# A change to a kernel

A Trainium2 kernel in raw Bass. Each change is traced through the code before it is run; then its result is given, and at the end why.

## The inputs

From the reference program:

~~~python
kernel_name = 'mk_audio_tower_d1_tok_audfeat512_r4_f1a555'
~~~

The reference program's inputs, by name, type and shape:

~~~text
x: float32 [64, 375, 128]
L0_tok_weight: float32 [128, 384]
L0_tok_bias: float32 [128]
L0_attn_Wk: float32 [128, 128]
L0_attn_bk: float32 [128]
L0_attn_Wq: float32 [128, 128]
L0_attn_bq: float32 [128]
L0_attn_Wv: float32 [128, 128]
L0_attn_bv: float32 [128]
L0_attn_Wp: float32 [128, 128]
L0_attn_bp: float32 [128]
L0_ffn_gate_w: float32 [8, 128]
L0_ffn_gate_b: float32 [8]
L0_ffn_sw1: float32 [2, 512, 128]
L0_ffn_sb1: float32 [2, 512]
L0_ffn_sw2: float32 [2, 128, 512]
L0_ffn_sb2: float32 [2, 128]
L0_ffn_rw1: float32 [8, 512, 128]
L0_ffn_rb1: float32 [8, 512]
L0_ffn_rw2: float32 [8, 128, 512]
L0_ffn_rb2: float32 [8, 128]
~~~

## The kernel

This version passes the check below. Parts that the changes do not touch are left out, as marked.

~~~python
from contextlib import ExitStack
import concourse.bass as bass
from concourse import mybir
F32 = mybir.dt.float32
F16 = mybir.dt.float16
BF16 = mybir.dt.bfloat16
I32 = mybir.dt.int32
ALU = mybir.AluOpType
ACT = mybir.ActivationFunctionType
X = mybir.AxisListType.X
ABSMAX = bass.bass_isa.ReduceOp.max
P = 128
B = 64
T = 125
CTX = 3
D = 128
E = 8
NS = 2
NE = E + NS
F = 512
FC = F // P
TOP = 2
EPS = 1e-5
GROUP = 4
NG = B // GROUP
GT = GROUP * T
TILE = 256
SUB = TILE // P
PART_GROUPS = (7, 9)
PART_B = [n * GROUP for n in PART_GROUPS]
PART_TILES = [(n * T * TOP + E * (TILE - 1)) // TILE for n in PART_B]
PART_TILES = [n + n % 2 for n in PART_TILES]
MAXB = max(PART_B)
PTILES = max(PART_TILES)
NTILES = sum(PART_TILES)
SLOTS = NTILES * TILE
MAXT = -(-MAXB * T // TILE)
SJ = B // 2
SJA = 4
WCOLS = NE * F
WGROUPS = 8
WSTEP = WCOLS // WGROUPS
TOPBITS = 0x7F800000
SCATTERS_PER_STEP = 1
ZROWS = 2
EXP_LN_TABLE = 6
GELU_TABLE = 10
LIFT = 2.0 ** 14
LEAST = 2.0 ** -40
def build(nc, d, out):
    x_tok = nc.dram_tensor("x_tok", [B * T, 2 * D], F16).ap()
    x_slots = nc.dram_tensor("x_slots", [SLOTS, 2 * D], F16).ap()
    y_slots = nc.dram_tensor("y_slots", [SLOTS, D], F32).ap()
    with ExitStack() as ctx:
        def sb(name, shape, dt):
            return ctx.enter_context(nc.sbuf_tensor(name, shape, dt))
        def psum(name, shape, dt):
            return ctx.enter_context(nc.psum_tensor(name, shape, dt))
        def sem(name):
            return ctx.enter_context(nc.semaphore(name))
# ... lines 61 to 65 left out
        v_ps, wp_ps = q_ps, qs_ps
        s_ps, t1_ps = xp_ps[:, 0, :], xp_ps[:, 1, :]
        lg_ps = t1_ps
        t2_ps, h_ps = y_ps[:, 0, :], y_ps[:, 1, :]
        pv_ps = t2_ps
        def rank_banks(h):
            n = PART_B[h] * E
            return (t2_ps[0:T, 0:n], t2_ps[0:T, n:2 * n] if h == 0 else h_ps[0:T, 0:n])
        wt = sb("wt", [P, CTX, D], F32)
        wmat = sb("wmat", [P, 6, D], F32)
        rope = sb("rope", [P, 4, T], F32)
        colb = sb("colb", [P, 4], F32)
        rowb = sb("rowb", [P, 5, D], F32)
        gateb = sb("gateb", [P, E], F32)
        ident = sb("ident", [P, P], F32)
        identh = sb("identh", [P, P], F16)
        maskl = sb("maskl", [P, 2, P], BF16)
        tri = sb("tri", [P, 2, P], BF16)
# ... lines 84 to 87 left out
        gatew = sb("gatew", [P, E], F32)
        b1 = sb("b1", [P, NE * FC], F32)
# ... lines 90 to 93 left out
        w32 = sb("w32", [P, 2, WCOLS], F32)
        whi = sb("whi", [P, 2, WCOLS], F16)
        wlo = sb("wlo", [P, 2, WCOLS], F16)
        gsplit = sb("gsplit", [P, 2, E], F16)
        mx = sb("mx", [P, 4], F32)
        mxall = sb("mxall", [P, 4], F32)
        pw = sb("pw", [P, 4], F32)
        up = sb("up", [P, 4], F32)
        down = sb("down", [P, 4], F32)
        yscale = sb("yscale", [P, 1], F32)
        flow = sb("flow", [P, 16 * 512], F32)
        taken = [0]
        def carve(n):
            taken[0] += n
            assert taken[0] <= 16 * 512
            return flow[:, taken[0] - n:taken[0]]
        x_in = carve(CTX * GT).rearrange("p (c n) -> p c n", c=CTX)
        h_all = sb("h_all", [P, B, D], F32)
# ... lines 112 to 116 left out
        ln_t = carve(GT)
        rparts = carve(4 * GT).rearrange("p (a n) -> p a n", a=4)
        q_t = carve(GT)
        k_t = carve(GT)
        v_tok = carve(GROUP * D).rearrange("p (b n) -> p b n", b=GROUP)
        sp = carve(GT)
        wei = carve(GT)
# ... lines 124 to 162 left out
        srow = sb("srow", [P, 2, 2 * D], F16)
        sidx = sb("sidx", [P, 2, TOP], I32)
        gidx = sb("gidx", [P, 2, GROUP, TOP], I32)
        s_setup = sem("setup_loaded")
        s_w32 = sem("weights_loaded")
        s_const = sem("consts_set")
        s_zero = sem("slots_zeroed")
        s_mx = sem("maxima_taken")
        s_mxall = sem("maxima_joined")
        s_scale = sem("scales_chain")
        s_gs = sem("gate_split")
        s_x = sem("x_loaded")
        s_h_mm = sem("h_products")
        s_h = sem("h_stored")
        s_st1a, s_st1, s_ve1, s_rs1, s_ln = (sem(n) for n in ("ln1_stats", "ln1_moments", "ln1_var_eps", "ln1_rstd", "ln1_done"))
        s_t1, s_lnt = sem("ln1_transposed"), sem("ln1_t_stored")
        s_qk, s_rp, s_rope = sem("qk_products"), sem("rope_parts"), sem("rope_done")
        s_v_mm, s_v = sem("v_products"), sem("v_stored")
        s_s, s_abs, s_exp, s_lnp, s_wei = (sem(n) for n in ("scores", "score_abs", "score_exp", "score_log", "weights_done"))
        s_pv, s_att, s_wp, s_hb, s_h2 = (sem(n) for n in ("pv_products", "att_stored", "wp_products", "h_plus_bp", "h2_done"))
        s_st2a, s_st2, s_ve2, s_rs2, s_xn = (sem(n) for n in ("ln2_stats", "ln2_moments", "ln2_var_eps", "ln2_rstd", "ln2_done"))
        s_xhi, s_xlo, s_xtok, s_hb2 = (sem(n) for n in ("x_high", "x_low", "x_tok_stored", "h2_plus_b2"))
        s_t2, s_xt, s_lg_mm, s_lg = (sem(n) for n in ("x_transposed", "x_t_stored", "gate_products", "logits_stored"))
        s_whi, s_wlo = sem("w_high"), sem("w_low")
# ... lines 187 to 199 left out
        s_y_mm, s_ysh = sem("unit_outputs"), sem("shared_added")
# ... lines 201 to 206 left out
        def done(eng, s, n, step=1):
            if isinstance(n, int):
                if n > 0:
                    eng.wait_ge(s, n * step)
            else:
                eng.wait_ge(s, n * step if step != 1 else n)
        def done_apart(eng, s, n, step=1):
            if isinstance(n, int):
                done(eng, s, n, step)
            else:
                value = eng.to_reg(n * step if step != 1 else n)
                eng.wait_ge(s_const, 1)
                eng.wait_ge(s, value)
        def upto(n):
            return min(n, NG) if isinstance(n, int) else n
        def pipeline(eng, stages, midway):
            stages = [(s[0], s[1], s[2] if len(s) > 2 else range(NG)) for s in stages]
            first = min(r.start - lag for _, lag, r in stages)
            last = max(r.stop - 1 - lag for _, lag, r in stages)
            lo = max(-lag for _, lag, _ in stages) + 1
            hi = min(NG - lag for _, lag, _ in stages)
            mid = PART_GROUPS[0] + 1
            def step(i, where):
                for stage, lag, r in stages:
                    if where + lag in r:
                        stage(i + lag)
            for i in range(first, lo):
                step(i, i)
            with eng.Fori(lo, mid - 1) as i:
                step(i, lo)
            step(mid - 1, mid - 1)
            midway()
            with eng.Fori(mid, hi) as i:
                step(i, mid)
            for i in range(hi, last + 1):
                step(i, i)
        N_SETUP = 15
        segments = [("shared", SJA, 0), ("routed", NTILES // 2, 0), ("shared", SJ - SJA, SJA)]
        def run_units(eng, step, unroll=1):
            starts = [sum(pairs for _, pairs, _ in segments[:m]) for m in range(len(segments))]
            total = starts[-1] + segments[-1][1]
            def at(p):
                def pair(k):
                    for (kind, pairs, first), start in zip(segments, starts):
                        if start <= p + k < start + pairs:
                            return kind, p + k - start + first
                    return None, 0
                return pair
            def step_in_loop(kind, i, c, local):
                step(i * unroll + c, lambda k: (kind, i * unroll + (local + k)), i, c)
            p = -2
            for (kind, pairs, first), start in zip(segments, starts):
                while p < start + 2:
                    step(p, at(p), 0, p)
                    p += 1
                turns = (pairs - 4) // unroll
                if turns > 0:
                    with eng.Fori(0, turns) as i:
                        for c in range(start + 2, start + 2 + unroll):
                            step_in_loop(kind, i, c, c - start + first)
                    p += turns * unroll
            while p < total:
                step(p, at(p), 0, p)
                p += 1
        def experts_of(engine, n, lo, hi):
            _, values = nc.values_load_multi_w_load_instructions(
                tile_ex[0:1, bass.ds(n + 2, 1), lo:hi].rearrange("p n k -> p (n k)"), engines=[engine],
                min_val=0, max_val=E - 1,
                skip_runtime_bounds_check_because="a count of passed boundaries between E experts is at most E - 1")
            return values
        @block.sync
        def _(sp_eng):
            eng = sp_eng
            loads = [(wt[:], d["wt"]), (rowb[:], d["rowb"]), (ident[:], d["ident"]), (wmat[:], d["wmat"]),
                     (rope[:], d["rope"]), (colb[:], d["colb"]), (maskl[:], d["maskl"]), (identh[:], d["identh"]),
                     (gateb[:], d["gateb"]), (gatew[:], d["gatew"]), (tri[:], d["tri"]),
                     (counts_const[:], d["counts"]), (b1[:, 0:E * FC], d["rb1"]), (b1[:, E * FC:], d["sb1"]),
                     (b2[:], d["rb2"])]
            assert len(loads) == N_SETUP
            x_d = d["x"]
            def load_x(g):
                done(eng, s_h_mm, g)
                eng.dma_start(x_in, x_d[:, :, bass.ds(g * GT, GT)]).then_inc(s_x, 16)
            def store_x_tok(g):
                done_apart(eng, s_xlo, g + 1)
                eng.dma_start(x_tok[bass.ds(g * GT, GT), :].rearrange("(b t) n -> t b n", t=T),
                              xsplit[0:T].rearrange("p b h n -> p b (h n)")).then_inc(s_xtok, 16)
            for n, (dst, src) in enumerate(loads):
                eng.dma_start(dst, src).then_inc(s_setup, 16)
                if n == 1:
                    load_x(0)
            eng.dma_start(w32[:, 0, 0:E * F], d["rw1"]).then_inc(s_w32, 16)
            eng.dma_start(w32[:, 0, E * F:], d["sw1"]).then_inc(s_w32, 16)
            eng.dma_start(w32[:, 1, 0:E * F], d["rw2"]).then_inc(s_w32, 16)
            eng.dma_start(w32[:, 1, E * F:], d["sw2"]).then_inc(s_w32, 16)
            eng.wait_ge(s_const, 3)
            rows = SLOTS // P // ZROWS
            eng.dma_start(x_slots.rearrange("(p a r) n -> p a (r n)", p=P, a=rows),
# ... lines 305 to 311 left out
            def load_rows(dst, h):
                eng.wait_ge(s_xtok, 16 * sum(PART_GROUPS[:h + 1]))
                b = sum(PART_B[:h])
                eng.dma_start(dst[0:T], x_tok[b * T:(b + PART_B[h]) * T, :].rearrange("(b t) n -> t b n", t=T)
                              ).then_inc(s_rows[h], 16)
# ... lines 317 to 326 left out
            def wait_scattered(h):
                for par in range(2):
                    eng.wait_ge(s_scat[par], 16 * TOP * sum(PART_B[:h + 1]) // 2)
            def load_tile(n, par):
                done_apart(eng, s_xp[par], n)
                eng.dma_start(xr_in[:, par], x_slots[bass.ds((n * 2 + par) * TILE, TILE), :]
                              .rearrange("(s p) n -> p s n", p=P)).then_inc(s_xr[par], 16)
            def store_tile(n, par):
                done_apart(eng, s_yr[par], n + 1)
                eng.dma_start(y_slots[bass.ds((n * 2 + par) * TILE, TILE), :]
                              .rearrange("(s p) n -> p s n", p=P), y_out[:, par]).then_inc(s_yst[par], 16)
# ... lines 338 to 362 left out
        def _(pool):
            eng = pool
            nc.gpsimd.memset(epsc[:, 0], EPS)
            nc.gpsimd.memset(epsc[:, 1], -0.5)
            nc.gpsimd.memset(ones64[:], 1.0).then_inc(s_const, 1)
            nc.gpsimd.memset(zeros[:], 0.0).then_inc(s_const, 2)
            eng.wait_ge(s_const, 3)
            eng.wait_ge(s_mx, 4)
            nc.gpsimd.partition_all_reduce(mxall[:], mx[:], P, ABSMAX).then_inc(s_mxall, 1)
            def rstd1(g):
                done(eng, s_st1, g + 1)
                nc.gpsimd.tensor_tensor(ve1[0:T], mv1[0:T, :, 1], epsc[0:T, 0], ALU.add).then_inc(s_ve1, 1)
                done(eng, s_ve1, g + 1)
                nc.gpsimd.tensor_tensor(rs1[0:T], ve1[0:T], epsc[0:T, 1], ALU.pow).then_inc(s_rs1, 1)
            def add_bp(g):
                done(eng, s_ln, g + 1)
                hg = h_all[0:T, bass.ds(g * GROUP, GROUP), :]
                nc.gpsimd.tensor_tensor(hg, hg, rowb[0:T, 2:3, :].to_broadcast([T, GROUP, D]), ALU.add).then_inc(s_hb, 1)
            def rope_add(g):
                done(eng, s_s, g)
                done(eng, s_rp, g + 1)
                nc.gpsimd.tensor_tensor(q_t, rparts[:, 0], rparts[:, 1], ALU.add)
                nc.gpsimd.tensor_tensor(k_t, rparts[:, 2], rparts[:, 3], ALU.add).then_inc(s_rope, 1)
            def rstd2(g):
                done(eng, s_st2, g + 1)
                nc.gpsimd.tensor_tensor(ve2[0:T], mv2[0:T, :, 1], epsc[0:T, 0], ALU.add).then_inc(s_ve2, 1)
                done(eng, s_ve2, g + 1)
                nc.gpsimd.tensor_tensor(rs2[0:T], ve2[0:T], epsc[0:T, 1], ALU.pow).then_inc(s_rs2, 1)
            def add_b2(g):
                done(eng, s_xn, g + 1)
                hg = h_all[0:T, bass.ds(g * GROUP, GROUP), :]
                nc.gpsimd.tensor_tensor(hg, hg, rowb[0:T, 3:4, :].to_broadcast([T, GROUP, D]), ALU.add).then_inc(s_hb2, 1)
            def scatter(n, part=0):
                rows, b0 = ((rows_a, 0), (rows_b, PART_B[0]))[part]
                for par in range(2):
                    done_apart(eng, s_scat[par], n, 16 * TOP)
                    nc.gpsimd.tensor_copy(sidx[0:T, par], pos[0:T, bass.ds(n * 2 + par, 1), :].rearrange("p b k -> p (b k)")).then_inc(s_stage, 1)
                    nc.gpsimd.tensor_copy(srow[0:T, par].bitcast(F32), rows[0:T, bass.ds(n * 2 + (par - b0), 1), :].rearrange("p b n -> p (b n)").bitcast(F32)).then_inc(s_stage, 1)
                for par in range(2):
                    done_apart(eng, s_stage, n * 2 + (par + 1), 2)
                    for k in range(TOP):
                        nc.gpsimd.indirect_dma_start(
                            x_slots, bass.IndirectOffsetOnAxis(ap=sidx[0:T, par, k:k + 1], axis=0),
                            srow[0:T, par], None).then_inc(s_scat[par], 16)
            def gather(n, par):
                done_apart(eng, s_gat[par], n, 16 * GROUP * TOP)
# ... lines 409 to 417 left out
            def start_scatter():
                eng.wait_ge(s_routed, 1)
                eng.wait_ge(s_zero, 16)
                eng.wait_ge(s_rows[0], 16)
                scatter(0)
            per_step = SCATTERS_PER_STEP
            steps = range(PART_GROUPS[0] + 1, NG + 1)
            def scatter_some(i):
                for m in range(per_step):
                    scatter((i - steps.start) * per_step + (1 + m))
            pipeline(eng, [(rstd2, -1), (rstd1, 2), (add_b2, -1), (rope_add, 1), (add_bp, 2), (scatter_some, 0, steps)], start_scatter)
            with eng.Fori(1 + len(steps) * per_step, PART_B[0] // 2) as n:
                scatter(n)
            eng.wait_ge(s_routed, 2)
            eng.wait_ge(s_rows[1], 16)
            with eng.Fori(PART_B[0] // 2, B // 2) as n:
                scatter(n, 1)
            for par in range(2):
                eng.wait_ge(s_yst[par], 16 * NTILES // 2)
            for par in range(2):
                gather(0, par)
# ... lines 439 to 441 left out
        @block.tensor
        def _(pe):
            eng = pe
            def h_mm(g):
                done(eng, s_h, g)
                done(eng, s_x, g + 1, 16)
                for b in range(GROUP):
                    for c in range(CTX):
                        last = nc.tensor.matmul(h_ps[0:T, b * D:(b + 1) * D], x_in[:, c, b * T:(b + 1) * T], wt[:, c, :],
                                                start=(c == 0), stop=(c == CTX - 1))
                last.then_inc(s_h_mm, 1)
            def t1(g):
                done(eng, s_lg, g - 2)
                done(eng, s_lnt, g)
                done(eng, s_ln, g + 1)
                for b in range(GROUP):
                    last = nc.tensor.transpose(t1_ps[:, b * T:(b + 1) * T], ln[0:T, b, :], ident[0:T, 0:T])
                last.then_inc(s_t1, 1)
            def qk(g):
                done(eng, s_v, g)
                done(eng, s_h2, g - 1)
                done(eng, s_rp, g)
                done(eng, s_lnt, g + 1)
                for n, dst in enumerate((q_ps, qs_ps, k_ps, ks_ps)):
                    last = nc.tensor.matmul(dst[:, 0:GT], wmat[:, n, :], ln_t, start=True, stop=True)
                last.then_inc(s_qk, 1)
            def v_mm(g):
                done(eng, s_rp, g + 1)
                for b in range(GROUP):
                    last = nc.tensor.matmul(v_ps[0:T, b * D:(b + 1) * D], ln_t[:, b * T:(b + 1) * T], wmat[:, 4, :],
                                            start=True, stop=True)
                last.then_inc(s_v_mm, 1)
            def s_mm(g):
                done(eng, s_wei, g)
                done(eng, s_rope, g + 1)
                nc.tensor.matmul(s_ps[0:T, 0:GT], maskl[0:T, 0, 0:T],
                                 maskl[0:T, 1:2, 0:T].to_broadcast([T, GROUP, T]), start=True, stop=False)
                for b in range(GROUP):
                    c = slice(b * T, (b + 1) * T)
                    last = nc.tensor.matmul(s_ps[0:T, c], q_t[:, c], k_t[:, c], start=False, stop=(b == GROUP - 1))
                last.then_inc(s_s, 1)
            def pv(g):
# ... lines 484 to 486 left out
                for b in range(GROUP):
                    c = slice(b * T, (b + 1) * T)
                    last = nc.tensor.matmul(pv_ps[:, c], v_tok[0:T, b, :], wei[0:T, c], start=True, stop=True)
                last.then_inc(s_pv, 1)
            def wp(g):
                done(eng, s_rp, upto(g + 2))
                done(eng, s_att, g + 1)
                for b in range(GROUP):
                    last = nc.tensor.matmul(wp_ps[0:T, b * D:(b + 1) * D], att_t[:, b * T:(b + 1) * T], wmat[:, 5, :],
                                            start=True, stop=True)
                last.then_inc(s_wp, 1)
            t2_h = t2_ps.bitcast(F16)
            def t2(g):
                done(eng, s_att, upto(g + 2))
                done(eng, s_xlo, g + 1)
                for h in range(2):
                    for b in range(GROUP):
                        c = h * 512 + b * P
                        last = nc.tensor.transpose(t2_h[:, c:c + T], xsplit[0:T, b, h, :], identh[0:T, 0:T])
                last.then_inc(s_t2, 1)
# ... lines 507 to 518 left out
            def ranks(h):
                eng.wait_ge(s_chosen, h + 1)
                eng.wait_ge(s_xt, sum(PART_GROUPS[:h + 1]))
                if h == 1:
                    eng.wait_ge(s_h, NG)
                for n, dst in enumerate(rank_banks(h)):
                    last = nc.tensor.matmul(dst, tri[0:T, n, 0:T], chosen[0:T, 0:PART_B[h] * E], start=True, stop=True)
                last.then_inc(s_rank, 1)
                eng.wait_ge(s_rank_read, h + 1)
            eng.wait_ge(s_setup, 16 * N_SETUP)
            pipeline(eng, [(s_mm, 0), (t1, 1), (qk, 1), (pv, 0), (h_mm, 3), (t2, -1), (v_mm, 1), (wp, 0), (lg, -1)], lambda: ranks(0))
            ranks(1)
            w8 = [w[:, :, :].bitcast(mybir.dt.uint8) for w in (whi, wlo)]
            def part(w, k, col, f):
                return w8[w][:, k, bass.ds(col * 2 + f * 2 * P, 2 * P)].bitcast(F16)
# ... lines 534 to 563 left out
            def up_step(u, kind, n, par, expert):
                if kind == "shared":
                    cols = bass.ds(n * 2 * T, 2 * T)
                    unit_up(u, par, xt_all[:, 0, cols], xt_all[:, 1, cols], 2 * T, (E + par) * F)
                if kind == "routed":
                    done(eng, s_xrt[par], n + 1)
                    unit_up(u, par, xr_t[:, par, 0], xr_t[:, par, 1], TILE, expert * F)
            def addresses(kind, k, expert):
                if kind == "routed":
                    for f in range(FC):
                        for w in range(2):
                            pe.lower_ap(part(w, k, expert * F, f))
# ... lines 576 to 610 left out
        def _(act):
            eng = act
            def load_table(table):
                eng.add_instruction(mybir.InstLoadActFuncSet(
                    name=nc.get_next_instruction_name(), engine=mybir.EngineType.Activation, act_func_set_id=table))
            def softplus_abs(g):
                done(eng, s_s, g + 1)
                nc.scalar.activation(sp[0:T], s_ps[0:T, 0:GT], ACT.Abs).then_inc(s_abs, 1)
            def softplus_log(g):
                done(eng, s_abs, g + 1)
                nc.scalar.activation(sp[0:T], sp[0:T], ACT.Exp, scale=-1.0).then_inc(s_exp, 1)
                done(eng, s_exp, g + 1)
                nc.scalar.activation(sp[0:T], sp[0:T], ACT.Ln, bias=1.0).then_inc(s_lnp, 1)
            def ln_t_out(g):
                done(eng, s_v_mm, g)
                done(eng, s_t1, g + 1)
                nc.scalar.activation(ln_t, t1_ps[:, 0:GT], ACT.Copy).then_inc(s_lnt, 1)
            def att_out(g):
                done(eng, s_wp, g)
                done(eng, s_pv, g + 1)
                nc.scalar.activation(att_t, pv_ps[:, 0:GT], ACT.Copy).then_inc(s_att, 1)
            def x_t_out(g):
                done_apart(eng, s_t2, g + 1)
                nc.scalar.activation(
                    xt_all[:, :, bass.ds(g * GT, GT)].rearrange("p h (b t) -> p h b t", b=GROUP),
                    t2_ps.bitcast(F16).rearrange("p (h b t) -> p h b t", h=2, b=GROUP)[:, :, :, 0:T], ACT.Copy).then_inc(s_xt, 1)
            def logits_out(g):
                done_apart(eng, s_lg_mm, g + 1)
                nc.scalar.activation(logits[0:T, bass.ds(g * GROUP, GROUP), :],
                                     lg_ps[0:T, 0:GROUP * E].rearrange("p (b e) -> p b e", e=E), ACT.Copy,
                                     scale=down[0:T, 3:4]).then_inc(s_lg, 1)
            def w_high(g):
                if isinstance(g, int) and g == 0:
                    eng.wait_ge(s_gs, 2)
                for n, scale in ((0, up[:, 0:1]), (1, up[:, 2:3])):
                    c = bass.ds(g * WSTEP, WSTEP)
                    last = nc.scalar.activation(whi[:, n, c], w32[:, n, c], ACT.Copy, scale=scale)
                last.then_inc(s_whi, 1)
            def router_exp(h):
                eng.wait_ge(s_centred, h + 1)
                b, n = sum(PART_B[:h]), PART_B[h]
                nc.scalar.activation(ra_all[0:T, 0:n * E].rearrange("p (b e) -> p b e", e=E), logits[0:T, b:b + n], ACT.Exp).then_inc(s_rexp, 1)
            load_table(EXP_LN_TABLE)
            pipeline(eng, [(softplus_abs, 0), (ln_t_out, 1), (softplus_log, 0), (w_high, 0, range(WGROUPS)), (att_out, 0), (x_t_out, -1), (logits_out, -1)],
                     lambda: router_exp(0))
            router_exp(1)
            def gelu(u, par, n, col):
                done_apart(eng, s_hlo, u - 1)
                for f in range(FC):
                    if f % 2 == 0:
                        done_apart(eng, s_pre[f // 2], u + 1)
                    last = nc.scalar.activation(gel[:, par, f * TILE:f * TILE + n],
                                                pre_ps[:, par, f // 2, (f % 2) * TILE:(f % 2) * TILE + n], ACT.Gelu,
                                                bias=b1[:, bass.ds(col + f, 1)], scale=down[:, 0:1])
                last.then_inc(s_gelu, 1)
            def xr_out(u, n, par):
                done(eng, s_pre[1], u - 1)
                done(eng, s_xp[par], n + 1)
                nc.scalar.activation(xr_t[:, par].rearrange("p h n -> p (h n)"),
                                     xp_ps[:, par, :].bitcast(F16)[:, 0:2 * TILE], ACT.Copy).then_inc(s_xrt[par], 1)
# ... lines 671 to 687 left out
        def _(dve):
            eng = dve
            chain = [0]
            def link(ins):
                chain[0] += 1
                ins.then_inc(s_scale, 1)
                dve.wait_ge(s_scale, chain[0])
            eng.wait_ge(s_setup, 16 * N_SETUP)
            eng.wait_ge(s_w32, 16 * 4)
            for n, src in enumerate((w32[:, 0, :], b1[:], w32[:, 1, :], gatew[:])):
                nc.vector.tensor_reduce(mx[:, n:n + 1], src, X, ALU.max, apply_absolute_value=True).then_inc(s_mx, 1)
            eng.wait_ge(s_mxall, 1)
            link(nc.vector.scalar_tensor_tensor(mxall[:, 1:2], mxall[:, 0:1], float(D), mxall[:, 1:2], ALU.mult, ALU.add))
            link(nc.vector.tensor_scalar(mxall[:], mxall[:], LEAST, None, ALU.max))
            link(nc.vector.tensor_scalar(pw[:].bitcast(I32), mxall[:].bitcast(I32), TOPBITS, None, ALU.bitwise_and))
            link(nc.vector.reciprocal(up[:], pw[:]))
            link(nc.vector.tensor_scalar(up[:], up[:], LIFT, None, ALU.mult))
            link(nc.vector.tensor_scalar(down[:], pw[:], 1.0 / LIFT, None, ALU.mult))
            link(nc.vector.tensor_tensor(yscale[:], down[:, 1:2], down[:, 2:3], ALU.mult))
            link(nc.vector.tensor_tensor(rowb[:, 3, :], rowb[:, 3, :], rowb[:, 4, :], ALU.add))
            nc.vector.tensor_scalar(gsplit[:, 0], gatew[:], up[:, 3:4], None, ALU.mult).then_inc(s_gs, 1)
            eng.wait_ge(s_gs, 1)
            nc.vector.scalar_tensor_tensor(gsplit[:, 1], gatew[:], up[:, 3:4], gsplit[:, 0], ALU.mult, ALU.subtract).then_inc(s_gs, 1)
            def rows(g):
                return h_all[0:T, bass.ds(g * GROUP, GROUP), :]
            def stats(g, st, s_src, s_a):
                done_apart(eng, s_src, g + 1)
                for b in range(GROUP):
                    last = nc.vector.bn_stats(st[0:T, b, :], rows(g)[:, b, :])
                last.then_inc(s_a, 1)
            def moments(g, st, mv, s_a, s_before, s_done):
                done_apart(eng, s_before, g)
                done_apart(eng, s_a, g + 1)
                for b in range(GROUP):
                    last = nc.vector.bn_aggr(mv[0:T, b, :], st[0:T, b, :])
                last.then_inc(s_done, 1)
            def stats1(g):
                done_apart(eng, s_st1, g)
                stats(g, st1, s_h, s_st1a)
            def stats2(g):
                done_apart(eng, s_st2, g)
                stats(g, st2, s_h2, s_st2a)
            def moments1(g):
                moments(g, st1, mv1, s_st1a, s_ln, s_st1)
            def moments2(g):
                moments(g, st2, mv2, s_st2a, s_xn, s_st2)
            def h_out(g):
                done(eng, s_h_mm, g + 1)
                nc.vector.tensor_tensor(rows(g), h_ps[0:T, 0:GROUP * D].rearrange("p (b n) -> p b n", n=D),
                                        rowb[0:T, 0:1, :].to_broadcast([T, GROUP, D]), ALU.add).then_inc(s_h, 1)
            def ln_out(g):
                done(eng, s_t1, g)
                done(eng, s_rs1, g + 1)
                for b in range(GROUP):
                    last = nc.vector.tensor_scalar(ln[0:T, b, :], h_all[0:T, bass.ds(g * GROUP + b, 1), :].rearrange("p b n -> p (b n)"),
                                                   mv1[0:T, b, 0:1], rs1[0:T, b:b + 1], ALU.subtract, ALU.mult)
                last.then_inc(s_ln, 1)
# ... lines 745 to 749 left out
                        rparts[:, n].rearrange("p (b t) -> p b t", t=T), src[:, 0:GT].rearrange("p (b t) -> p b t", t=T),
                        colb[:, n:n + 1], rope[:, n:n + 1, :].to_broadcast([P, GROUP, T]), ALU.add, ALU.mult)
                last.then_inc(s_rp, 1)
            def v_out(g):
                done(eng, s_pv, g)
                done(eng, s_v_mm, g + 1)
                nc.vector.tensor_tensor(v_tok[0:T], v_ps[0:T, 0:GROUP * D].rearrange("p (b n) -> p b n", n=D),
                                        rowb[0:T, 1:2, :].to_broadcast([T, GROUP, D]), ALU.add).then_inc(s_v, 1)
            def weights(g):
                done(eng, s_pv, g)
                done(eng, s_lnp, g + 1)
                nc.vector.scalar_tensor_tensor(wei[0:T], s_ps[0:T, 0:GT], 0.0, sp[0:T], ALU.max, ALU.add).then_inc(s_wei, 1)
            def h2_out(g):
                done(eng, s_hb, g + 1)
                done(eng, s_wp, g + 1)
                nc.vector.tensor_tensor(rows(g), wp_ps[0:T, 0:GROUP * D].rearrange("p (b n) -> p b n", n=D), rows(g),
                                        ALU.add).then_inc(s_h2, 1)
            def x_out(g):
                done(eng, s_xlo, g)
                done(eng, s_rs2, g + 1)
# ... lines 770 to 779 left out
            def w_low(g):
                done(eng, s_whi, g + 1)
                for n, scale in ((0, up[:, 0:1]), (1, up[:, 2:3])):
                    c = bass.ds(g * WSTEP, WSTEP)
                    last = nc.vector.scalar_tensor_tensor(wlo[:, n, c], w32[:, n, c], scale, whi[:, n, c], ALU.mult, ALU.subtract)
                last.then_inc(s_wlo, 1)
            n_r = [0]
            def link_r(ins):
                n_r[0] += 1
                ins.then_inc(s_r, 1)
                dve.wait_ge(s_r, n_r[0])
            def routing(h):
                nb, b0, tiles, t0 = PART_B[h], sum(PART_B[:h]), PART_TILES[h], sum(PART_TILES[:h])
                def over_e(v):
                    return v.rearrange("p (b e) -> p b e", e=1).to_broadcast([T, nb, E])
                def over_b(v):
                    return v.rearrange("p (b e) -> p b e", b=1).to_broadcast([T, nb, E])
                L = logits[0:T, b0:b0 + nb]
                A, C = (v[0:T, 0:nb * E].rearrange("p (b e) -> p b e", e=E) for v in (ra_all, rc_all))
# ... lines 799 to 850 left out
                nc.vector.tensor_copy(pos[0:T, b0:b0 + nb], posf[0:T, 0:nb]).then_inc(s_routed, 1)
                eng.wait_ge(s_routed, h + 1)
            link_r(nc.vector.memset(tile_ex[:], 0))
            pipeline(eng, [(h2_out, -1), (h_out, 2), (stats2, -1), (stats1, 2), (moments2, -1), (moments1, 2),
                           (weights, 0), (x_out, -1), (rope_parts, 1), (ln_out, 2), (v_out, 1),
                           (w_low, 0, range(WGROUPS))], lambda: routing(0))
            routing(1)
            def split(u, par, n):
                g = gel[:, par].rearrange("p (f n) -> p f n", f=FC)[:, :, 0:n]
                done(eng, s_y_mm, u - 1)
                done(eng, s_gelu, u + 1)
                nc.vector.tensor_scalar(hhi[:, par, :, 0:n], g, up[:, 1:2], None, ALU.mult).then_inc(s_hhi, 1)
                done(eng, s_hhi, u + 1)
                nc.vector.scalar_tensor_tensor(hlo[:, par, :, 0:n], g, up[:, 1:2], hhi[:, par, :, 0:n], ALU.mult, ALU.subtract).then_inc(s_hlo, 1)
            def add_shared(u, j):
                done(eng, s_y_mm, u + 1)
                hj = h_all[0:T, bass.ds(j * 2, 2), :]
                nc.vector.scalar_tensor_tensor(hj, y_ps[0:T, :, 0:D], yscale[0:T], hj, ALU.mult, ALU.add).then_inc(s_ysh, 1)
            def tile_output(u, n, par, e):
                done(eng, s_yst[par], n, 16)
                done(eng, s_y_mm, u + 1)
                nc.vector.scalar_tensor_tensor(
                    y_out[:, par], y_ps[:, par, 0:SUB * D].rearrange("p (s n) -> p s n", n=D), yscale[:],
                    b2[:, bass.ds(e, 1), :].to_broadcast([P, SUB, D]), ALU.mult, ALU.add).then_inc(s_yr[par], 1)
# ... lines 875 to 908 left out
def kernel(**inputs):
# ... lines 910 to 913 left out
    def arr(name):
        return np.asarray(inputs[name])
    def cols(v):
        return v.reshape(-1, 1)
    def on_all(v):
        return np.broadcast_to(v, (P,) + v.shape)
# ... lines 920 to 923 left out
    sin = np.repeat(np.sin(angle), 2, axis=0) * np.tile([-1.0, 1.0], D // 2)[:, None]
    q_scale = float(D) ** -0.5
    rope = np.stack([cos * q_scale, sin * q_scale, cos, sin], axis=1).astype(np.float32)
# ... lines 927 to 956 left out
    d = {k: nc.dram_tensor(f"in_{k}", v.shape, mybir.dt.from_np(v.dtype), kind="ExternalInput").ap() for k, v in arrays.items()}
    out = nc.dram_tensor("out", [B, T, D], F32, kind="ExternalOutput").ap()
# ... lines 959 to 962 left out
~~~

## The check

Each version is built for the chip and then run in the instruction-level simulator with its race detector on. The run must end, and the outputs must be finite and agree with the reference within bounds. A version can fail by a data race, a semaphore race, a deadlock, NaN or inf, wrong values, a read of memory that it has not written, or a refusal by the build. The simulator fills memory that was never written with NaN and refuses most reads of bytes that still belong to an earlier tile.

## Change 1, to the kernel above

~~~diff
--- before.py
+++ after.py
@@ -42,6 +42,7 @@
 WSTEP = WCOLS // WGROUPS
 TOPBITS = 0x7F800000
 SCATTERS_PER_STEP = 1
+BPARTS = 3
 ZROWS = 2
 EXP_LN_TABLE = 6
 GELU_TABLE = 10
@@ -76,6 +77,8 @@
         rope = sb("rope", [P, 4, T], F32)
         colb = sb("colb", [P, 4], F32)
         rowb = sb("rowb", [P, 5, D], F32)
+        bias = sb("bias", [BPARTS, 3, D], BF16)
+        onesh = sb("onesh", [BPARTS, P], BF16)
         gateb = sb("gateb", [P, E], F32)
         ident = sb("ident", [P, P], F32)
         identh = sb("identh", [P, P], F16)
@@ -117,6 +120,8 @@
         ln_t = carve(GT)
         rparts = carve(4 * GT).rearrange("p (a n) -> p a n", a=4)
         q_t = carve(GT)
+        bias_parts = rparts.rearrange("p a n -> p (a n)")[0:BPARTS, 0:12 * D].rearrange("p (k r n) -> p k r n", k=4, r=3)
+        part16 = q_t[0:BPARTS, 0:3 * D // 2].bitcast(BF16).rearrange("p (r n) -> p r n", r=3)
         k_t = carve(GT)
         v_tok = carve(GROUP * D).rearrange("p (b n) -> p b n", b=GROUP)
         sp = carve(GT)
@@ -163,7 +168,8 @@
         srow = sb("srow", [P, 2, 2 * D], F16)
         sidx = sb("sidx", [P, 2, TOP], I32)
         gidx = sb("gidx", [P, 2, GROUP, TOP], I32)
-        s_setup = sem("setup_loaded")
+        s_first, s_setup = sem("first_setup_loaded"), sem("setup_loaded")
+        s_bias_chain, s_bias = sem("bias_chain"), sem("bias_parts_done")
         s_w32 = sem("weights_loaded")
         s_const = sem("consts_set")
         s_zero = sem("slots_zeroed")
@@ -179,7 +185,7 @@
         s_qk, s_rp, s_rope = sem("qk_products"), sem("rope_parts"), sem("rope_done")
         s_v_mm, s_v = sem("v_products"), sem("v_stored")
         s_s, s_abs, s_exp, s_lnp, s_wei = (sem(n) for n in ("scores", "score_abs", "score_exp", "score_log", "weights_done"))
-        s_pv, s_att, s_wp, s_hb, s_h2 = (sem(n) for n in ("pv_products", "att_stored", "wp_products", "h_plus_bp", "h2_done"))
+        s_pv, s_att, s_wp, s_h2 = (sem(n) for n in ("pv_products", "att_stored", "wp_products", "h2_done"))
         s_st2a, s_st2, s_ve2, s_rs2, s_xn = (sem(n) for n in ("ln2_stats", "ln2_moments", "ln2_var_eps", "ln2_rstd", "ln2_done"))
         s_xhi, s_xlo, s_xtok, s_hb2 = (sem(n) for n in ("x_high", "x_low", "x_tok_stored", "h2_plus_b2"))
         s_t2, s_xt, s_lg_mm, s_lg = (sem(n) for n in ("x_transposed", "x_t_stored", "gate_products", "logits_stored"))
@@ -240,7 +246,7 @@
                 step(i, mid)
             for i in range(hi, last + 1):
                 step(i, i)
-        N_SETUP = 15
+        N_FIRST, N_SETUP = 3, 12
         segments = [("shared", SJA, 0), ("routed", NTILES // 2, 0), ("shared", SJ - SJA, SJA)]
         def run_units(eng, step, unroll=1):
             starts = [sum(pairs for _, pairs, _ in segments[:m]) for m in range(len(segments))]
@@ -277,12 +283,12 @@
         @block.sync
         def _(sp_eng):
             eng = sp_eng
-            loads = [(wt[:], d["wt"]), (rowb[:], d["rowb"]), (ident[:], d["ident"]), (wmat[:], d["wmat"]),
-                     (rope[:], d["rope"]), (colb[:], d["colb"]), (maskl[:], d["maskl"]), (identh[:], d["identh"]),
-                     (gateb[:], d["gateb"]), (gatew[:], d["gatew"]), (tri[:], d["tri"]),
+            first_loads = [(wt[:], d["wt"]), (rowb[:], d["rowb"]), (ident[:], d["ident"])]
+            loads = [(wmat[:], d["wmat"]), (rope[:], d["rope"]), (colb[:], d["colb"]), (maskl[:], d["maskl"]),
+                     (identh[:], d["identh"]), (gateb[:], d["gateb"]), (gatew[:], d["gatew"]), (tri[:], d["tri"]),
                      (counts_const[:], d["counts"]), (b1[:, 0:E * FC], d["rb1"]), (b1[:, E * FC:], d["sb1"]),
                      (b2[:], d["rb2"])]
-            assert len(loads) == N_SETUP
+            assert len(first_loads) == N_FIRST and len(loads) == N_SETUP
             x_d = d["x"]
             def load_x(g):
                 done(eng, s_h_mm, g)
@@ -291,10 +297,11 @@
                 done_apart(eng, s_xlo, g + 1)
                 eng.dma_start(x_tok[bass.ds(g * GT, GT), :].rearrange("(b t) n -> t b n", t=T),
                               xsplit[0:T].rearrange("p b h n -> p b (h n)")).then_inc(s_xtok, 16)
-            for n, (dst, src) in enumerate(loads):
+            for dst, src in first_loads:
+                eng.dma_start(dst, src).then_inc(s_first, 16)
+            load_x(0)
+            for dst, src in loads:
                 eng.dma_start(dst, src).then_inc(s_setup, 16)
-                if n == 1:
-                    load_x(0)
             eng.dma_start(w32[:, 0, 0:E * F], d["rw1"]).then_inc(s_w32, 16)
             eng.dma_start(w32[:, 0, E * F:], d["sw1"]).then_inc(s_w32, 16)
             eng.dma_start(w32[:, 1, 0:E * F], d["rw2"]).then_inc(s_w32, 16)
@@ -364,20 +371,18 @@
             eng = pool
             nc.gpsimd.memset(epsc[:, 0], EPS)
             nc.gpsimd.memset(epsc[:, 1], -0.5)
+            nc.gpsimd.memset(onesh[:], 1.0)
             nc.gpsimd.memset(ones64[:], 1.0).then_inc(s_const, 1)
             nc.gpsimd.memset(zeros[:], 0.0).then_inc(s_const, 2)
             eng.wait_ge(s_const, 3)
-            eng.wait_ge(s_mx, 4)
-            nc.gpsimd.partition_all_reduce(mxall[:], mx[:], P, ABSMAX).then_inc(s_mxall, 1)
+            def join_maxima(g):
+                eng.wait_ge(s_mx, 4)
+                nc.gpsimd.partition_all_reduce(mxall[:], mx[:], P, ABSMAX).then_inc(s_mxall, 1)
             def rstd1(g):
                 done(eng, s_st1, g + 1)
                 nc.gpsimd.tensor_tensor(ve1[0:T], mv1[0:T, :, 1], epsc[0:T, 0], ALU.add).then_inc(s_ve1, 1)
                 done(eng, s_ve1, g + 1)
                 nc.gpsimd.tensor_tensor(rs1[0:T], ve1[0:T], epsc[0:T, 1], ALU.pow).then_inc(s_rs1, 1)
-            def add_bp(g):
-                done(eng, s_ln, g + 1)
-                hg = h_all[0:T, bass.ds(g * GROUP, GROUP), :]
-                nc.gpsimd.tensor_tensor(hg, hg, rowb[0:T, 2:3, :].to_broadcast([T, GROUP, D]), ALU.add).then_inc(s_hb, 1)
             def rope_add(g):
                 done(eng, s_s, g)
                 done(eng, s_rp, g + 1)
@@ -389,7 +394,6 @@
                 done(eng, s_ve2, g + 1)
                 nc.gpsimd.tensor_tensor(rs2[0:T], ve2[0:T], epsc[0:T, 1], ALU.pow).then_inc(s_rs2, 1)
             def add_b2(g):
-                done(eng, s_xn, g + 1)
                 hg = h_all[0:T, bass.ds(g * GROUP, GROUP), :]
                 nc.gpsimd.tensor_tensor(hg, hg, rowb[0:T, 3:4, :].to_broadcast([T, GROUP, D]), ALU.add).then_inc(s_hb2, 1)
             def scatter(n, part=0):
@@ -398,7 +402,6 @@
                     done_apart(eng, s_scat[par], n, 16 * TOP)
                     nc.gpsimd.tensor_copy(sidx[0:T, par], pos[0:T, bass.ds(n * 2 + par, 1), :].rearrange("p b k -> p (b k)")).then_inc(s_stage, 1)
                     nc.gpsimd.tensor_copy(srow[0:T, par].bitcast(F32), rows[0:T, bass.ds(n * 2 + (par - b0), 1), :].rearrange("p b n -> p (b n)").bitcast(F32)).then_inc(s_stage, 1)
-                for par in range(2):
                     done_apart(eng, s_stage, n * 2 + (par + 1), 2)
                     for k in range(TOP):
                         nc.gpsimd.indirect_dma_start(
@@ -425,13 +428,16 @@
             def scatter_some(i):
                 for m in range(per_step):
                     scatter((i - steps.start) * per_step + (1 + m))
-            pipeline(eng, [(rstd2, -1), (rstd1, 2), (add_b2, -1), (rope_add, 1), (add_bp, 2), (scatter_some, 0, steps)], start_scatter)
+            pipeline(eng, [(rstd2, -1), (rstd1, 2), (rope_add, 1), (join_maxima, 1, range(1)), (scatter_some, 0, steps)], start_scatter)
             with eng.Fori(1 + len(steps) * per_step, PART_B[0] // 2) as n:
                 scatter(n)
             eng.wait_ge(s_routed, 2)
             eng.wait_ge(s_rows[1], 16)
             with eng.Fori(PART_B[0] // 2, B // 2) as n:
                 scatter(n, 1)
+            eng.wait_ge(s_ysh, SJA)
+            with eng.Fori(0, NG) as g:
+                add_b2(g)
             for par in range(2):
                 eng.wait_ge(s_yst[par], 16 * NTILES // 2)
             for par in range(2):
@@ -442,18 +448,28 @@
         @block.tensor
         def _(pe):
             eng = pe
+            def add_bias(bank, n):
+                nc.tensor.matmul(bank[0:T, 0:GROUP * D], onesh[:, 0:T], bias[:, n:n + 1, :].to_broadcast([BPARTS, GROUP, D]),
+                                 start=True, stop=False)
             def h_mm(g):
                 done(eng, s_h, g)
                 done(eng, s_x, g + 1, 16)
+                if isinstance(g, int) and g == 0:
+                    eng.wait_ge(s_first, 16 * N_FIRST)
+                    eng.wait_ge(s_const, 3)
+                    eng.wait_ge(s_bias, 1)
+                add_bias(h_ps, 0)
                 for b in range(GROUP):
                     for c in range(CTX):
                         last = nc.tensor.matmul(h_ps[0:T, b * D:(b + 1) * D], x_in[:, c, b * T:(b + 1) * T], wt[:, c, :],
-                                                start=(c == 0), stop=(c == CTX - 1))
+                                                start=False, stop=(c == CTX - 1 and b == GROUP - 1))
                 last.then_inc(s_h_mm, 1)
             def t1(g):
                 done(eng, s_lg, g - 2)
                 done(eng, s_lnt, g)
                 done(eng, s_ln, g + 1)
+                if isinstance(g, int) and g == 0:
+                    eng.wait_ge(s_setup, 16 * N_SETUP)
                 for b in range(GROUP):
                     last = nc.tensor.transpose(t1_ps[:, b * T:(b + 1) * T], ln[0:T, b, :], ident[0:T, 0:T])
                 last.then_inc(s_t1, 1)
@@ -467,9 +483,10 @@
                 last.then_inc(s_qk, 1)
             def v_mm(g):
                 done(eng, s_rp, g + 1)
+                add_bias(v_ps, 1)
                 for b in range(GROUP):
                     last = nc.tensor.matmul(v_ps[0:T, b * D:(b + 1) * D], ln_t[:, b * T:(b + 1) * T], wmat[:, 4, :],
-                                            start=True, stop=True)
+                                            start=False, stop=(b == GROUP - 1))
                 last.then_inc(s_v_mm, 1)
             def s_mm(g):
                 done(eng, s_wei, g)
@@ -491,9 +508,10 @@
             def wp(g):
                 done(eng, s_rp, upto(g + 2))
                 done(eng, s_att, g + 1)
+                add_bias(wp_ps, 2)
                 for b in range(GROUP):
                     last = nc.tensor.matmul(wp_ps[0:T, b * D:(b + 1) * D], att_t[:, b * T:(b + 1) * T], wmat[:, 5, :],
-                                            start=True, stop=True)
+                                            start=False, stop=(b == GROUP - 1))
                 last.then_inc(s_wp, 1)
             t2_h = t2_ps.bitcast(F16)
             def t2(g):
@@ -525,7 +543,6 @@
                     last = nc.tensor.matmul(dst, tri[0:T, n, 0:T], chosen[0:T, 0:PART_B[h] * E], start=True, stop=True)
                 last.then_inc(s_rank, 1)
                 eng.wait_ge(s_rank_read, h + 1)
-            eng.wait_ge(s_setup, 16 * N_SETUP)
             pipeline(eng, [(s_mm, 0), (t1, 1), (qk, 1), (pv, 0), (h_mm, 3), (t2, -1), (v_mm, 1), (wp, 0), (lg, -1)], lambda: ranks(0))
             ranks(1)
             w8 = [w[:, :, :].bitcast(mybir.dt.uint8) for w in (whi, wlo)]
@@ -629,6 +646,14 @@
                 done(eng, s_wp, g)
                 done(eng, s_pv, g + 1)
                 nc.scalar.activation(att_t, pv_ps[:, 0:GT], ACT.Copy).then_inc(s_att, 1)
+            def h_out(g):
+                done_apart(eng, s_h_mm, g + 1)
+                nc.scalar.activation(h_all[0:T, bass.ds(g * GROUP, GROUP), :],
+                                     h_ps[0:T, 0:GROUP * D].rearrange("p (b n) -> p b n", n=D), ACT.Copy).then_inc(s_h, 1)
+            def v_out(g):
+                done(eng, s_pv, g)
+                done(eng, s_v_mm, g + 1)
+                nc.scalar.activation(v_tok[0:T], v_ps[0:T, 0:GROUP * D].rearrange("p (b n) -> p b n", n=D), ACT.Copy).then_inc(s_v, 1)
             def x_t_out(g):
                 done_apart(eng, s_t2, g + 1)
                 nc.scalar.activation(
@@ -651,7 +676,8 @@
                 b, n = sum(PART_B[:h]), PART_B[h]
                 nc.scalar.activation(ra_all[0:T, 0:n * E].rearrange("p (b e) -> p b e", e=E), logits[0:T, b:b + n], ACT.Exp).then_inc(s_rexp, 1)
             load_table(EXP_LN_TABLE)
-            pipeline(eng, [(softplus_abs, 0), (ln_t_out, 1), (softplus_log, 0), (w_high, 0, range(WGROUPS)), (att_out, 0), (x_t_out, -1), (logits_out, -1)],
+            pipeline(eng, [(softplus_abs, 0), (ln_t_out, 1), (softplus_log, 0), (w_high, 0, range(WGROUPS)), (att_out, 0), (h_out, 3),
+                           (x_t_out, -1), (v_out, 1), (logits_out, -1)],
                      lambda: router_exp(0))
             router_exp(1)
             def gelu(u, par, n, col):
@@ -692,22 +718,39 @@
                 chain[0] += 1
                 ins.then_inc(s_scale, 1)
                 dve.wait_ge(s_scale, chain[0])
-            eng.wait_ge(s_setup, 16 * N_SETUP)
-            eng.wait_ge(s_w32, 16 * 4)
-            for n, src in enumerate((w32[:, 0, :], b1[:], w32[:, 1, :], gatew[:])):
-                nc.vector.tensor_reduce(mx[:, n:n + 1], src, X, ALU.max, apply_absolute_value=True).then_inc(s_mx, 1)
-            eng.wait_ge(s_mxall, 1)
-            link(nc.vector.scalar_tensor_tensor(mxall[:, 1:2], mxall[:, 0:1], float(D), mxall[:, 1:2], ALU.mult, ALU.add))
-            link(nc.vector.tensor_scalar(mxall[:], mxall[:], LEAST, None, ALU.max))
-            link(nc.vector.tensor_scalar(pw[:].bitcast(I32), mxall[:].bitcast(I32), TOPBITS, None, ALU.bitwise_and))
-            link(nc.vector.reciprocal(up[:], pw[:]))
-            link(nc.vector.tensor_scalar(up[:], up[:], LIFT, None, ALU.mult))
-            link(nc.vector.tensor_scalar(down[:], pw[:], 1.0 / LIFT, None, ALU.mult))
-            link(nc.vector.tensor_tensor(yscale[:], down[:, 1:2], down[:, 2:3], ALU.mult))
-            link(nc.vector.tensor_tensor(rowb[:, 3, :], rowb[:, 3, :], rowb[:, 4, :], ALU.add))
-            nc.vector.tensor_scalar(gsplit[:, 0], gatew[:], up[:, 3:4], None, ALU.mult).then_inc(s_gs, 1)
-            eng.wait_ge(s_gs, 1)
-            nc.vector.scalar_tensor_tensor(gsplit[:, 1], gatew[:], up[:, 3:4], gsplit[:, 0], ALU.mult, ALU.subtract).then_inc(s_gs, 1)
+            eng.wait_ge(s_first, 16 * N_FIRST)
+            n_b = [0]
+            def link_b(ins):
+                n_b[0] += 1
+                ins.then_inc(s_bias_chain, 1)
+                dve.wait_ge(s_bias_chain, n_b[0])
+            rest = bias_parts[:, 3]
+            link_b(nc.vector.tensor_copy(rest, rowb[0:BPARTS, 0:3, :]))
+            for k in range(BPARTS):
+                link_b(nc.vector.tensor_copy(part16[:], rest))
+                link_b(nc.vector.tensor_copy(bias_parts[:, k], part16[:]))
+                link_b(nc.vector.tensor_tensor(rest, rest, bias_parts[:, k], ALU.subtract))
+            link_b(nc.vector.tensor_scalar(rest, bias_parts[:, 0], ident[0:BPARTS, 0:1], None, ALU.mult))
+            link_b(nc.vector.scalar_tensor_tensor(rest, bias_parts[:, 1], ident[0:BPARTS, 1:2], rest, ALU.mult, ALU.add))
+            link_b(nc.vector.scalar_tensor_tensor(rest, bias_parts[:, 2], ident[0:BPARTS, 2:3], rest, ALU.mult, ALU.add))
+            nc.vector.tensor_copy(bias[:], rest).then_inc(s_bias, 1)
+            def scales(g):
+                eng.wait_ge(s_setup, 16 * N_SETUP)
+                eng.wait_ge(s_w32, 16 * 4)
+                for n, src in enumerate((w32[:, 0, :], b1[:], w32[:, 1, :], gatew[:])):
+                    nc.vector.tensor_reduce(mx[:, n:n + 1], src, X, ALU.max, apply_absolute_value=True).then_inc(s_mx, 1)
+                eng.wait_ge(s_mxall, 1)
+                link(nc.vector.scalar_tensor_tensor(mxall[:, 1:2], mxall[:, 0:1], float(D), mxall[:, 1:2], ALU.mult, ALU.add))
+                link(nc.vector.tensor_scalar(mxall[:], mxall[:], LEAST, None, ALU.max))
+                link(nc.vector.tensor_scalar(pw[:].bitcast(I32), mxall[:].bitcast(I32), TOPBITS, None, ALU.bitwise_and))
+                link(nc.vector.reciprocal(up[:], pw[:]))
+                link(nc.vector.tensor_scalar(up[:], up[:], LIFT, None, ALU.mult))
+                link(nc.vector.tensor_scalar(down[:], pw[:], 1.0 / LIFT, None, ALU.mult))
+                link(nc.vector.tensor_tensor(yscale[:], down[:, 1:2], down[:, 2:3], ALU.mult))
+                link(nc.vector.tensor_tensor(rowb[:, 3, :], rowb[:, 3, :], rowb[:, 4, :], ALU.add))
+                nc.vector.tensor_scalar(gsplit[:, 0], gatew[:], up[:, 3:4], None, ALU.mult).then_inc(s_gs, 1)
+                eng.wait_ge(s_gs, 1)
+                nc.vector.scalar_tensor_tensor(gsplit[:, 1], gatew[:], up[:, 3:4], gsplit[:, 0], ALU.mult, ALU.subtract).then_inc(s_gs, 1)
             def rows(g):
                 return h_all[0:T, bass.ds(g * GROUP, GROUP), :]
             def stats(g, st, s_src, s_a):
@@ -731,10 +774,6 @@
                 moments(g, st1, mv1, s_st1a, s_ln, s_st1)
             def moments2(g):
                 moments(g, st2, mv2, s_st2a, s_xn, s_st2)
-            def h_out(g):
-                done(eng, s_h_mm, g + 1)
-                nc.vector.tensor_tensor(rows(g), h_ps[0:T, 0:GROUP * D].rearrange("p (b n) -> p b n", n=D),
-                                        rowb[0:T, 0:1, :].to_broadcast([T, GROUP, D]), ALU.add).then_inc(s_h, 1)
             def ln_out(g):
                 done(eng, s_t1, g)
                 done(eng, s_rs1, g + 1)
@@ -750,17 +789,12 @@
                         rparts[:, n].rearrange("p (b t) -> p b t", t=T), src[:, 0:GT].rearrange("p (b t) -> p b t", t=T),
                         colb[:, n:n + 1], rope[:, n:n + 1, :].to_broadcast([P, GROUP, T]), ALU.add, ALU.mult)
                 last.then_inc(s_rp, 1)
-            def v_out(g):
-                done(eng, s_pv, g)
-                done(eng, s_v_mm, g + 1)
-                nc.vector.tensor_tensor(v_tok[0:T], v_ps[0:T, 0:GROUP * D].rearrange("p (b n) -> p b n", n=D),
-                                        rowb[0:T, 1:2, :].to_broadcast([T, GROUP, D]), ALU.add).then_inc(s_v, 1)
             def weights(g):
                 done(eng, s_pv, g)
                 done(eng, s_lnp, g + 1)
                 nc.vector.scalar_tensor_tensor(wei[0:T], s_ps[0:T, 0:GT], 0.0, sp[0:T], ALU.max, ALU.add).then_inc(s_wei, 1)
             def h2_out(g):
-                done(eng, s_hb, g + 1)
+                done(eng, s_ln, g + 1)
                 done(eng, s_wp, g + 1)
                 nc.vector.tensor_tensor(rows(g), wp_ps[0:T, 0:GROUP * D].rearrange("p (b n) -> p b n", n=D), rows(g),
                                         ALU.add).then_inc(s_h2, 1)
@@ -851,8 +885,8 @@
                 nc.vector.tensor_copy(pos[0:T, b0:b0 + nb], posf[0:T, 0:nb]).then_inc(s_routed, 1)
                 eng.wait_ge(s_routed, h + 1)
             link_r(nc.vector.memset(tile_ex[:], 0))
-            pipeline(eng, [(h2_out, -1), (h_out, 2), (stats2, -1), (stats1, 2), (moments2, -1), (moments1, 2),
-                           (weights, 0), (x_out, -1), (rope_parts, 1), (ln_out, 2), (v_out, 1),
+            pipeline(eng, [(h2_out, -1), (stats1, 2), (stats2, -1), (moments1, 2), (moments2, -1),
+                           (weights, 0), (x_out, -1), (rope_parts, 1), (ln_out, 2), (scales, 1, range(1)),
                            (w_low, 0, range(WGROUPS))], lambda: routing(0))
             routing(1)
             def split(u, par, n):
@@ -863,6 +897,8 @@
                 done(eng, s_hhi, u + 1)
                 nc.vector.scalar_tensor_tensor(hlo[:, par, :, 0:n], g, up[:, 1:2], hhi[:, par, :, 0:n], ALU.mult, ALU.subtract).then_inc(s_hlo, 1)
             def add_shared(u, j):
+                if isinstance(j, int) and j == SJA:
+                    eng.wait_ge(s_hb2, NG)
                 done(eng, s_y_mm, u + 1)
                 hj = h_all[0:T, bass.ds(j * 2, 2), :]
                 nc.vector.scalar_tensor_tensor(hj, y_ps[0:T, :, 0:D], yscale[0:T], hj, ALU.mult, ALU.add).then_inc(s_ysh, 1)
~~~

### Trace

1. Hunks in order.
- Constants: adds `BPARTS = 3`.
- SBUF: adds `bias` [3,3,128] BF16 (768 B) and `onesh` [3,128] BF16 (256 B). `bias_parts` aliases `rparts`, and `part16` aliases `q_t`.
- Semaphores: adds `s_first`, `s_bias_chain`, `s_bias`; drops `s_hb`.
- Sync: 15 setup loads become 3 on `s_first` and 12 on `s_setup`; `load_x(0)` comes after the first three.
- Pool: memset of `onesh`; the maxima join becomes a stage; `add_bp` is removed; `add_b2` moves after all scatters; the two `par` loops of `scatter` merge.
- PE: `add_bias` opens the groups in `h_ps`, `v_ps`, `wp_ps`; the setup wait moves into `t1(0)`.
- ACT: gains `h_out` (lag 3) and `v_out` (lag 1).
- DVE: gains the bias prologue and the `scales` stage; loses `h_out` and `v_out`; `h2_out` waits on `s_ln`; `add_shared` waits on `s_hb2` at `j == SJA`.

2. Shapes of the aliases. `rparts` is 4*500 = 2000 floats, and 12*128 = 1536 fit, viewed as [3,4,3,128]. `q_t[0:3, 0:192]` as BF16 is 384 = 3*128 elements. `q_t` is carved on the line before. SBUF grows by 1 KiB, which is small.

3. Bias arithmetic. `rest` takes `rowb[0:3, 0:3]`. For k = 0..2, `part16` rounds `rest` to BF16, `bias_parts[:, k]` holds it back in fp32, and `rest` loses it. Every step passes through `link_b`, so each same-engine read after write has a semaphore wait. Then `rest` becomes the sum over k of part k times `ident[0:3, k:k+1]`: partition p keeps part p, an exact BF16 number. Ones over K = 3 add the three parts, about 24 bits of the bias. Every partition of `rowb` must hold the same row; its construction lies in `kernel`, partly left out, and `on_all` is the visible broadcasting helper. `rowb` and `ident` are both in `first_loads`, and DVE waits for 48 on `s_first`, the full total of three DMAs.

4. Does the scratch collide with its later owners? `rope_parts(0)` writes `rparts` on DVE after `s_qk`, which depends on `h_mm(0)` and so on `s_bias`. Pool writes `q_t` in `rope_add(0)` after `s_rp`. Both follow the last bias copy.

5. Accumulation. `add_bias` writes [125, 512] fp32, one bank, with `start=True`; the later products use `start=False` on column slices of that bank and row range. The Trainium skill's PSUM page says first_mm sets the written bits of its outputs and later matmuls add there. No second start occurs inside a group. `s_mm` already has this form, a BF16 broadcast followed by fp32 slices, so operand types mix legally. `onesh` precedes the `s_const` increments in Pool order, each core handling its own share in order, and PE waits for 3.

6. Bank reuse. `h_mm(g)` waits `s_h` ≥ g, now from ACT's read. `v_mm(g)` overwrites `q_ps` after `s_rp` ≥ g+1; ACT reads it, and `qk(g+1)` waits `s_v` ≥ g+1. `wp(g)` writes `qs_ps` after `s_rp` ≥ g+2; `qk(g+2)` waits `s_h2` ≥ g+1. `ranks(1)` waits `s_h` ≥ 16 before `h_ps`. No engine pair overlaps.

7. Are the setup loads read too early? DVE runs `rope_parts(0)` at i = -1, before `scales`, using `colb` and `rope`. It waits `s_qk` ≥ 1, and PE's `qk(0)` follows `t1(0)` at i = -1, an integer peeled step with the wait for 192. The order is transitive. `h_mm(0)` runs at i = -3, also peeled, and needs only `wt`, `x_in`, `onesh` and `bias`, all waited for. ACT's `w_high(0)` at i = 0 waits `s_gs` ≥ 2, which implies `up`, `down` and `w32`. `lg` is partly left out, but `t2(0)` ahead of it at i = 1 waits `s_xlo` ≥ 1, issued by DVE after `scales`.

8. Deadlock in the prologue? At i = -1 DVE issues `stats1(1)`, `moments1(1)`, `rope_parts(0)`, `ln_out(1)`, `scales`. Pool issues `rstd1(1)`, `rope_add(0)`, `join_maxima`. Pool needs `s_st1` = 2 and `s_rp` = 1, both before `scales`; then `s_mx` = 4 lets the join run and `s_mxall` releases DVE. PE's `t1(0)` needs `ln_out(0)` from i = -2, after `h_out(0)` on ACT at i = -3. This closes. `range(1)` with lag 1 appears only at i = -1, since the loop tests use where = 2 and 8.

9. Steady step i = 5. ACT: abs(5), `ln_t_out(6)`, log(5), `w_high(5)`, `att_out(5)`, `h_out(8)`, `x_t_out(4)`, `v_out(6)`, `logits_out(4)`. PE: `s_mm(5)`, `t1(6)`, `qk(6)`, `pv(5)`, `h_mm(8)`, `t2(4)`, `v_mm(6)`, `wp(5)`, `lg(4)`. `h_mm(8)` needs `s_h` 8 from `h_out(7)` at i = 4. `v_out(6)` needs `v_mm(6)`, which needs `rope_parts(6)`; that needs `qk(6)`, whose `s_v` ≥ 6 came at i = 4 and whose `s_h2` ≥ 5 is DVE's first stage now. DVE's `stats1(7)` needs `s_h` 8, from i = 4. No cycle appears in the printed waits. At the last step i = 16 only lag -1 stages and `scatter_some` remain.

10. Waits lost with `add_bp` and `add_b2`. `add_bp` held Pool until `s_ln`, protecting `rs1` from the next `rstd1`. Now `rstd1(g)` waits `s_st1` ≥ g+1, and `moments1(g)` itself waits `s_ln` ≥ g. For `rs2`, `moments2(g)` waits `s_xn` ≥ g. `h2_out(g)` overwrites rows that `ln_out` read, with `s_ln` ≥ g+1 waited. Each is covered.

11. `scatter`: for par 0, two copies, then a wait for 4n+2; for par 1, two more, then 4n+4. Only those increments are outstanding, and reuse of `sidx` and `srow` still waits on `s_scat[par]`.

12. `add_b2` against `add_shared`. Pool waits `s_ysh` ≥ 4, met by pairs 0..3 exactly; pair 4 waits `s_hb2` ≥ 16. Is `j == 4` an integer? `run_units` begins at p = -2 and ends at total-1, so its lookahead is forward and the current pair has k = 0; segment three starts in peeled steps, with integer 4. `dve_step` is left out, so how it passes j is unseen. `add_b2` follows every scatter in Pool order, so routed tiles are not held up, and DVE reaches pair 4 without `gather`. `rowb[:, 3]` was finished in `scales`, before `s_ysh`. A wait on `s_hb2` before the first pairs would cycle, but no printed line holds one, and old pairs 0..3 (groups 0 and 1) were ordered through `rope_add`.

13. Weighing. No fault follows from the printed lines. The riskiest new access is Pool's late in-place add over all of `h_all` while DVE is in the unit phase; `eng.wait_ge(s_ysh, SJA)` and `eng.wait_ge(s_hb2, NG)` close it on both sides. The remaining risk is an unseen `s_hb2` wait. The forecast is a pass.

Verdict before the run: it passes the check (chance of passing: 85 in 100).

### Result

The version passed the check.

## Why change 1 passed

A near version failed with a data race:

~~~text
RaceCondition: Single-core race (core 0)
READ(onesh) without proper synchronization with prior op WRITE(onesh) which is Pool instruction #7, but this READ is only synchronized with Pool instructions through #4.
Prior Instruction I-334 :  PL Memset out=[dt.bfloat16@onesh_set:[[128, 3], [1, 128]]] mode=Const constant=16256 
Current Instruction I-915 :  PE Matmult wait:S[bias_parts_done]>=1 out=[dt.float32@y_ps_set+512:[[1024, 125], [1, 512]]] in=[dt.bfloat16@bias_set:[[384, 3], [0, 4], [1, 128]], dt.bfloat16@onesh_set:[[128, 3], [1, 125]]] start_tensor_calc=True stop_tensor_calc=False tile_size=(32, 128) tile_position=(0, 0) 
~~~

From that version to this one:

~~~diff
--- before.py
+++ after.py
@@ -457,4 +457,5 @@
                 if isinstance(g, int) and g == 0:
                     eng.wait_ge(s_first, 16 * N_FIRST)
+                    eng.wait_ge(s_const, 3)
                     eng.wait_ge(s_bias, 1)
                 add_bias(h_ps, 0)
~~~

The change adds a cross-engine read. `add_bias` on PE reads `onesh`, which Pool writes with `nc.gpsimd.memset(onesh[:], 1.0)`. The line that keeps it right is `eng.wait_ge(s_const, 3)` in `h_mm` at g = 0.

`s_const` rises by 1 on the `ones64` memset and by 2 on the `zeros` memset. The value 3 therefore needs both, and both follow the `onesh` memset in Pool's program order. Core 0 serves partitions 0 to 2 of `onesh` and the first partitions of the other two, so its share of `onesh` comes first. The Trainium skill's GPSIMD page has an instruction complete only when all eight cores are done.

The near version lacks that one line. Its first matmul, I-915, writes `y_ps_set+512` (the bank of `h_ps`) and carries the wait `S[bias_parts_done]>=1`; the waits ahead of it in `h_mm(0)` are on `s_x` and `s_first`, both raised by DMAs. The semaphore `bias_parts_done` comes from DVE, whose prologue waits only for `s_first` and its own chain. None of these waits follows Pool's memset. The message names the pair: I-334, the Pool memset of `onesh` and Pool instruction #7, against PE's read, synchronized only through #4.

The deciding rule, that a cross-engine read needs a wait descending from the write, comes from the message and the skill's statement that engines synchronize only through semaphores. The starting kernel has no `onesh`. The near version on a chip: not run.

The trace in hindsight. Step 5 decided it: `onesh` is written before the `s_const` increments in Pool order, "and PE waits for 3". That is the one wait the near version lacks. Step 13 ranked the late `add_b2` as the riskiest access instead; the near run shows the tight spot was `onesh`, which step 5 had already closed.

The recounts hold: 48 on `s_first`, 192 on `s_setup`, 4n+2 and 4n+4 on `s_stage`, and loop tests at 2 and 8.

Step 12 rested on the left-out `dve_step` for how `j` arrives, and guessed that the old pairs 0 to 3 were ordered through `rope_add`. The pass settles, for the simulator, that no unseen `s_hb2` wait deadlocks and that the `rowb` rows serve the bias.

To carry over. When a change gives PE a new operand that Pool sets once at the start, check that the first reader waits, directly or through another engine's chain, on a semaphore raised by that memset or by a later Pool compute instruction or drain. A wait on another engine's chain that never waited for Pool does not order the read.
